# Deeper gather prefetch on the GpSimd queue and a later copy of the layer-0 shared operand

A Trainium2 kernel in raw Bass, reviewed for correctness before it was run.

## The reference

~~~python
import numpy as np
import jax
import jax.numpy as jnp
def _softmax(x, axis=-1):
    return jax.nn.softmax(x, axis=axis)
def _gelu(x):
    return jax.nn.gelu(x, approximate=True)
def _silu(x):
    return jax.nn.silu(x)
def _sigmoid(x):
    return jax.nn.sigmoid(x)
def _layernorm(x, axis=-1, eps=1e-05):
    m = jnp.mean(x, axis=axis, keepdims=True)
    v = jnp.var(x, axis=axis, keepdims=True)
    return (x - m) / jnp.sqrt(v + eps)
def _scatter_add(tgt, idx, src, axis=0):
    return tgt.at[idx].add(src)
def _segment_sum(src, seg, n):
    return jax.ops.segment_sum(src, seg, n)
kernel_name = 'mk_dlrm_tower_d1_rec_r8_4e9ac8'
def setup_inputs(seed: int=0):
    np.random.seed(seed)
    _w = jnp.asarray
    def _rec_inputs():
        import jax
        import jax.numpy as jnp
        _tk = jax.random.key(seed)
        dense_ctx = jax.random.normal(jax.random.fold_in(_tk, 190), (2048, 16), jnp.float32)
        ids = jnp.stack([jax.random.randint(jax.random.fold_in(_tk, 200 + f), (2048,), 0, v, jnp.int32) for f, v in enumerate([1250, 1250, 12500, 1250, 125000, 1000, 1250, 1250, 125000, 1250, 1250, 1250, 1000, 1250, 1250, 12500, 1000, 12500, 1250, 12500, 1250, 1250, 12500, 1250, 12500, 125000, 12500, 125000, 125000, 1000, 12500, 1250, 1000, 1250, 125000, 12500, 1000, 1250, 1250])], axis=1)
        tbl_0 = 0.05 * jax.random.normal(jax.random.fold_in(_tk, 500 + 0), (1250, 16), jnp.float32)
        tbl_1 = 0.05 * jax.random.normal(jax.random.fold_in(_tk, 500 + 1), (1250, 16), jnp.float32)
        tbl_2 = 0.05 * jax.random.normal(jax.random.fold_in(_tk, 500 + 2), (12500, 16), jnp.float32)
        tbl_3 = 0.05 * jax.random.normal(jax.random.fold_in(_tk, 500 + 3), (1250, 16), jnp.float32)
        tbl_4 = 0.05 * jax.random.normal(jax.random.fold_in(_tk, 500 + 4), (125000, 16), jnp.float32)
        tbl_5 = 0.05 * jax.random.normal(jax.random.fold_in(_tk, 500 + 5), (1000, 16), jnp.float32)
        tbl_6 = 0.05 * jax.random.normal(jax.random.fold_in(_tk, 500 + 6), (1250, 16), jnp.float32)
        tbl_7 = 0.05 * jax.random.normal(jax.random.fold_in(_tk, 500 + 7), (1250, 16), jnp.float32)
        tbl_8 = 0.05 * jax.random.normal(jax.random.fold_in(_tk, 500 + 8), (125000, 16), jnp.float32)
        tbl_9 = 0.05 * jax.random.normal(jax.random.fold_in(_tk, 500 + 9), (1250, 16), jnp.float32)
        tbl_10 = 0.05 * jax.random.normal(jax.random.fold_in(_tk, 500 + 10), (1250, 16), jnp.float32)
        tbl_11 = 0.05 * jax.random.normal(jax.random.fold_in(_tk, 500 + 11), (1250, 16), jnp.float32)
        tbl_12 = 0.05 * jax.random.normal(jax.random.fold_in(_tk, 500 + 12), (1000, 16), jnp.float32)
        tbl_13 = 0.05 * jax.random.normal(jax.random.fold_in(_tk, 500 + 13), (1250, 16), jnp.float32)
        tbl_14 = 0.05 * jax.random.normal(jax.random.fold_in(_tk, 500 + 14), (1250, 16), jnp.float32)
        tbl_15 = 0.05 * jax.random.normal(jax.random.fold_in(_tk, 500 + 15), (12500, 16), jnp.float32)
        tbl_16 = 0.05 * jax.random.normal(jax.random.fold_in(_tk, 500 + 16), (1000, 16), jnp.float32)
        tbl_17 = 0.05 * jax.random.normal(jax.random.fold_in(_tk, 500 + 17), (12500, 16), jnp.float32)
        tbl_18 = 0.05 * jax.random.normal(jax.random.fold_in(_tk, 500 + 18), (1250, 16), jnp.float32)
        tbl_19 = 0.05 * jax.random.normal(jax.random.fold_in(_tk, 500 + 19), (12500, 16), jnp.float32)
        tbl_20 = 0.05 * jax.random.normal(jax.random.fold_in(_tk, 500 + 20), (1250, 16), jnp.float32)
        tbl_21 = 0.05 * jax.random.normal(jax.random.fold_in(_tk, 500 + 21), (1250, 16), jnp.float32)
        tbl_22 = 0.05 * jax.random.normal(jax.random.fold_in(_tk, 500 + 22), (12500, 16), jnp.float32)
        tbl_23 = 0.05 * jax.random.normal(jax.random.fold_in(_tk, 500 + 23), (1250, 16), jnp.float32)
        tbl_24 = 0.05 * jax.random.normal(jax.random.fold_in(_tk, 500 + 24), (12500, 16), jnp.float32)
        tbl_25 = 0.05 * jax.random.normal(jax.random.fold_in(_tk, 500 + 25), (125000, 16), jnp.float32)
        tbl_26 = 0.05 * jax.random.normal(jax.random.fold_in(_tk, 500 + 26), (12500, 16), jnp.float32)
        tbl_27 = 0.05 * jax.random.normal(jax.random.fold_in(_tk, 500 + 27), (125000, 16), jnp.float32)
        tbl_28 = 0.05 * jax.random.normal(jax.random.fold_in(_tk, 500 + 28), (125000, 16), jnp.float32)
        tbl_29 = 0.05 * jax.random.normal(jax.random.fold_in(_tk, 500 + 29), (1000, 16), jnp.float32)
        tbl_30 = 0.05 * jax.random.normal(jax.random.fold_in(_tk, 500 + 30), (12500, 16), jnp.float32)
        tbl_31 = 0.05 * jax.random.normal(jax.random.fold_in(_tk, 500 + 31), (1250, 16), jnp.float32)
        tbl_32 = 0.05 * jax.random.normal(jax.random.fold_in(_tk, 500 + 32), (1000, 16), jnp.float32)
        tbl_33 = 0.05 * jax.random.normal(jax.random.fold_in(_tk, 500 + 33), (1250, 16), jnp.float32)
        tbl_34 = 0.05 * jax.random.normal(jax.random.fold_in(_tk, 500 + 34), (125000, 16), jnp.float32)
        tbl_35 = 0.05 * jax.random.normal(jax.random.fold_in(_tk, 500 + 35), (12500, 16), jnp.float32)
        tbl_36 = 0.05 * jax.random.normal(jax.random.fold_in(_tk, 500 + 36), (1000, 16), jnp.float32)
        tbl_37 = 0.05 * jax.random.normal(jax.random.fold_in(_tk, 500 + 37), (1250, 16), jnp.float32)
        tbl_38 = 0.05 * jax.random.normal(jax.random.fold_in(_tk, 500 + 38), (1250, 16), jnp.float32)
        _rk = jax.random.fold_in(_tk, 7)
        W_top1 = 0.0606339 * jax.random.normal(jax.random.fold_in(_tk, 801), (272, 512), jnp.float32)
        W_top2 = 0.0441942 * jax.random.normal(jax.random.fold_in(_tk, 802), (512, 256), jnp.float32)
        W_top3 = 0.0625 * jax.random.normal(jax.random.fold_in(_tk, 803), (256, 1), jnp.float32)
        b_top1 = jnp.zeros((512,), jnp.float32)
        b_top2 = jnp.zeros((256,), jnp.float32)
        return (dense_ctx, ids, tbl_0, tbl_1, tbl_2, tbl_3, tbl_4, tbl_5, tbl_6, tbl_7, tbl_8, tbl_9, tbl_10, tbl_11, tbl_12, tbl_13, tbl_14, tbl_15, tbl_16, tbl_17, tbl_18, tbl_19, tbl_20, tbl_21, tbl_22, tbl_23, tbl_24, tbl_25, tbl_26, tbl_27, tbl_28, tbl_29, tbl_30, tbl_31, tbl_32, tbl_33, tbl_34, tbl_35, tbl_36, tbl_37, tbl_38, W_top1, b_top1, W_top2, b_top2, W_top3)
    dense_ctx, ids, tbl_0, tbl_1, tbl_2, tbl_3, tbl_4, tbl_5, tbl_6, tbl_7, tbl_8, tbl_9, tbl_10, tbl_11, tbl_12, tbl_13, tbl_14, tbl_15, tbl_16, tbl_17, tbl_18, tbl_19, tbl_20, tbl_21, tbl_22, tbl_23, tbl_24, tbl_25, tbl_26, tbl_27, tbl_28, tbl_29, tbl_30, tbl_31, tbl_32, tbl_33, tbl_34, tbl_35, tbl_36, tbl_37, tbl_38, W_top1, b_top1, W_top2, b_top2, W_top3 = _rec_inputs()
    def _L0_rec_setup():
        import jax, jax.numpy as jnp
        import numpy as np
        B, F0, D = (256, 39, 16)
        LAYER_SIZES = [128, 128, 128]
        key = jax.random.key(seed)
        ks = jax.random.split(key, 1 + 2 * len(LAYER_SIZES))
        inputs = jax.random.normal(ks[0], (B, F0, D), dtype=jnp.float32)
        out = {'inputs': inputs}
        field_nums = [F0]
        for i, size in enumerate(LAYER_SIZES):
            fk = field_nums[-1]
            fan_in = F0 * fk
            scale = np.sqrt(2.0 / (fan_in + size)).astype(np.float32)
            out[f'w{i}'] = jax.random.normal(ks[1 + 2 * i], (F0, fk, size), dtype=jnp.float32) * scale
            out[f'b{i}'] = jnp.zeros((size,), dtype=jnp.float32)
            field_nums.append(size // 2)
        return out
    _L0_rec_all = _L0_rec_setup()
    _L0_rec_in = {k: v for k, v in _L0_rec_all.items() if k in ('w0', 'w1', 'w2', 'b0', 'b1', 'b2')}
    del _L0_rec_all
    return {'dense_ctx': dense_ctx, 'ids': ids, 'tbl_0': tbl_0, 'tbl_1': tbl_1, 'tbl_2': tbl_2, 'tbl_3': tbl_3, 'tbl_4': tbl_4, 'tbl_5': tbl_5, 'tbl_6': tbl_6, 'tbl_7': tbl_7, 'tbl_8': tbl_8, 'tbl_9': tbl_9, 'tbl_10': tbl_10, 'tbl_11': tbl_11, 'tbl_12': tbl_12, 'tbl_13': tbl_13, 'tbl_14': tbl_14, 'tbl_15': tbl_15, 'tbl_16': tbl_16, 'tbl_17': tbl_17, 'tbl_18': tbl_18, 'tbl_19': tbl_19, 'tbl_20': tbl_20, 'tbl_21': tbl_21, 'tbl_22': tbl_22, 'tbl_23': tbl_23, 'tbl_24': tbl_24, 'tbl_25': tbl_25, 'tbl_26': tbl_26, 'tbl_27': tbl_27, 'tbl_28': tbl_28, 'tbl_29': tbl_29, 'tbl_30': tbl_30, 'tbl_31': tbl_31, 'tbl_32': tbl_32, 'tbl_33': tbl_33, 'tbl_34': tbl_34, 'tbl_35': tbl_35, 'tbl_36': tbl_36, 'tbl_37': tbl_37, 'tbl_38': tbl_38, 'W_top1': W_top1, 'b_top1': b_top1, 'W_top2': W_top2, 'b_top2': b_top2, 'W_top3': W_top3, 'L0_rec_w0': _L0_rec_in['w0'], 'L0_rec_w1': _L0_rec_in['w1'], 'L0_rec_w2': _L0_rec_in['w2'], 'L0_rec_b0': _L0_rec_in['b0'], 'L0_rec_b1': _L0_rec_in['b1'], 'L0_rec_b2': _L0_rec_in['b2']}
def reference(dense_ctx, ids, tbl_0, tbl_1, tbl_2, tbl_3, tbl_4, tbl_5, tbl_6, tbl_7, tbl_8, tbl_9, tbl_10, tbl_11, tbl_12, tbl_13, tbl_14, tbl_15, tbl_16, tbl_17, tbl_18, tbl_19, tbl_20, tbl_21, tbl_22, tbl_23, tbl_24, tbl_25, tbl_26, tbl_27, tbl_28, tbl_29, tbl_30, tbl_31, tbl_32, tbl_33, tbl_34, tbl_35, tbl_36, tbl_37, tbl_38, W_top1, b_top1, W_top2, b_top2, W_top3, L0_rec_w0, L0_rec_w1, L0_rec_w2, L0_rec_b0, L0_rec_b1, L0_rec_b2):
    import jax
    import jax.numpy as jnp
    def _L0_rec_ref(inputs, w0, w1, w2, b0, b1, b2):
        import jax, jax.numpy as jnp
        import numpy as np
        B, F0, D = (256, 39, 16)
        LAYER_SIZES = [128, 128, 128]
        x0 = inputs
        xk = inputs
        params = [(w0, b0), (w1, b1), (w2, b2)]
        n_layers = len(params)
        direct = []
        for idx, (W, b) in enumerate(params):
            z = jnp.einsum('bhd,bkd,hks->bsd', x0, xk, W) + b[None, :, None]
            z = jax.nn.relu(z)
            if idx != n_layers - 1:
                half = z.shape[1] // 2
                xk = z[:, :half, :]
                direct.append(z[:, half:, :])
            else:
                direct.append(z)
        logit = jnp.sum(jnp.concatenate(direct, axis=1), axis=-1)
        return logit
    e = jnp.stack([tbl_0[ids[:, 0]], tbl_1[ids[:, 1]], tbl_2[ids[:, 2]], tbl_3[ids[:, 3]], tbl_4[ids[:, 4]], tbl_5[ids[:, 5]], tbl_6[ids[:, 6]], tbl_7[ids[:, 7]], tbl_8[ids[:, 8]], tbl_9[ids[:, 9]], tbl_10[ids[:, 10]], tbl_11[ids[:, 11]], tbl_12[ids[:, 12]], tbl_13[ids[:, 13]], tbl_14[ids[:, 14]], tbl_15[ids[:, 15]], tbl_16[ids[:, 16]], tbl_17[ids[:, 17]], tbl_18[ids[:, 18]], tbl_19[ids[:, 19]], tbl_20[ids[:, 20]], tbl_21[ids[:, 21]], tbl_22[ids[:, 22]], tbl_23[ids[:, 23]], tbl_24[ids[:, 24]], tbl_25[ids[:, 25]], tbl_26[ids[:, 26]], tbl_27[ids[:, 27]], tbl_28[ids[:, 28]], tbl_29[ids[:, 29]], tbl_30[ids[:, 30]], tbl_31[ids[:, 31]], tbl_32[ids[:, 32]], tbl_33[ids[:, 33]], tbl_34[ids[:, 34]], tbl_35[ids[:, 35]], tbl_36[ids[:, 36]], tbl_37[ids[:, 37]], tbl_38[ids[:, 38]]], axis=1)
    z = _L0_rec_ref(e, L0_rec_w0, L0_rec_w1, L0_rec_w2, L0_rec_b0, L0_rec_b1, L0_rec_b2)
    z = z.reshape(z.shape[0], -1)
    h = jnp.concatenate([z, dense_ctx], axis=1)
    h = jnp.maximum(h @ W_top1 + b_top1, 0.0)
    h = jnp.maximum(h @ W_top2 + b_top2, 0.0)
    y = h @ W_top3
    return y
_drawn_inputs = setup_inputs
def setup_inputs(seed=0):
    import zlib
    import numpy as np
    out = dict(_drawn_inputs(seed))
    spreads = {'b_top1': (0.0, 2.0),
     'b_top2': (0.0, 2.0),
     'L0_rec_b0': (0.0, 0.339),
     'L0_rec_b1': (0.0, 0.527),
     'L0_rec_b2': (0.0, 0.8)}
    factors = {'tbl_0': 8.0,
     'tbl_1': 8.0,
     'tbl_2': 8.0,
     'tbl_3': 8.0,
     'tbl_4': 8.0,
     'tbl_5': 8.0,
     'tbl_6': 8.0,
     'tbl_7': 8.0,
     'tbl_8': 8.0,
     'tbl_9': 8.0,
     'tbl_10': 8.0,
     'tbl_11': 8.0,
     'tbl_12': 8.0,
     'tbl_13': 8.0,
     'tbl_14': 8.0,
     'tbl_15': 8.0,
     'tbl_16': 8.0,
     'tbl_17': 8.0,
     'tbl_18': 8.0,
     'tbl_19': 8.0,
     'tbl_20': 8.0,
     'tbl_21': 8.0,
     'tbl_22': 8.0,
     'tbl_23': 8.0,
     'tbl_24': 8.0,
     'tbl_25': 8.0,
     'tbl_26': 8.0,
     'tbl_27': 8.0,
     'tbl_28': 8.0,
     'tbl_29': 8.0,
     'tbl_30': 8.0,
     'tbl_31': 8.0,
     'tbl_32': 8.0,
     'tbl_33': 8.0,
     'tbl_34': 8.0,
     'tbl_35': 8.0,
     'tbl_36': 8.0,
     'tbl_37': 8.0,
     'tbl_38': 8.0,
     'L0_rec_w0': 8.0,
     'L0_rec_w1': 6.25,
     'L0_rec_w2': 4.662,
     'dense_ctx': 8.0}
    for name, (base, spread) in spreads.items():
        noise = np.random.default_rng([zlib.crc32(name.encode()), seed]).standard_normal(out[name].shape)
        drawn = base * np.exp(spread * noise) if base else spread * noise
        out[name] = jnp.asarray(drawn.astype(out[name].dtype))
    for name, factor in factors.items():
        out[name] = (out[name] * factor).astype(out[name].dtype)
    return out
~~~

## The kernel before

This version passed the check below.

~~~python
from contextlib import ExitStack
import concourse.bass as bass
import concourse.mybir as mybir
import numpy as np
B, F, D = 2048, 39, 16
S, H = 128, 64
N = B * D
CB = 32
CN = CB * D
CHUNKS = B // CB
FG = 128 // CB
GATHERS = -(-F // FG)
LAST_FG = F - (FG - 1) * GATHERS
SHIFTS = (F + 1) // 2
JT = 3
T0 = -(-SHIFTS // JT)
LAST0 = (SHIFTS - JT * (T0 - 1)) * F
XROWS = F + SHIFTS - 1
TK = -(-F // 2)
G0, GK = -(-T0 // 2), TK // 2
PAIR = 2
STORES = -(-F // GATHERS) + -(-(XROWS - F) // GATHERS)
WHOLE, BY_POOL, BY_DVE = "whole", "low parts by GpSimd", "low parts by VectorE"
KINDS = {
    0: [BY_POOL, BY_DVE, BY_POOL, WHOLE],
    1: [WHOLE, BY_POOL, BY_DVE, BY_POOL, WHOLE, BY_POOL, WHOLE, BY_DVE, BY_POOL, WHOLE],
}
KINDS[2] = KINDS[1]
WHOLE_SLOTS, POOL_SLOTS, SPLIT_SLOTS = 3, 2, 5
AFTER, OUT2, XA, OUT0 = 9, 5, 2, 5
T1, T2 = 512, 256
CTX = 16
MB = 512
STAGED = {0: 0, 1: T0, 2: T0 + TK}
TURNED = T0 + 2 * TK
ALL_TILES = TURNED + T0
class Group:
    def __init__(self, stage, chunk, g, counts):
        total = T0 if stage == 0 else TK
        self.stage, self.chunk, self.g, self.kind = stage, chunk, g, KINDS[stage][g]
        self.tiles = range(PAIR * g, min(PAIR * (g + 1), total))
        self.ends_layer = self.tiles[-1] == total - 1
        self.rows = 128 if stage else (LAST0 if self.ends_layer else JT * F)
        self.split = self.kind != WHOLE
        self.n = counts["all"]
        self.k = counts["split"]
        self.of_kind = counts[self.kind]
        counts["all"] += 1
        counts["split"] += self.split
        counts[self.kind] += 1
        self.slot = self.of_kind % {WHOLE: WHOLE_SLOTS, BY_POOL: POOL_SLOTS, BY_DVE: 1}[self.kind]
        self.split_slot = self.k % SPLIT_SLOTS
def plan():
    counts = dict.fromkeys(("all", "split", WHOLE, BY_POOL, BY_DVE), 0)
    order = [(0, 0)]
    for c in range(CHUNKS):
        order += [(1, c)] + [(0, c + 1)] * (c + 1 < CHUNKS) + [(2, c)]
    return {(stage, c): [Group(stage, c, g, counts) for g in range(len(KINDS[stage]))]
            for stage, c in order}
PLAN = plan()
EVERY = [g for gs in PLAN.values() for g in gs]
SPLITS = [g for g in EVERY if g.split]
WHOLES = [g for g in EVERY if not g.split]
LIKE = 2
PER = {"all": sum(map(len, KINDS.values())),
       "split": sum(k != WHOLE for ks in KINDS.values() for k in ks),
       BY_POOL: sum(k == BY_POOL for ks in KINDS.values() for k in ks),
       BY_DVE: sum(k == BY_DVE for ks in KINDS.values() for k in ks)}
assert (PER["all"] - PER["split"]) % WHOLE_SLOTS == 0
assert PER[BY_POOL] % POOL_SLOTS == 0 and PER["split"] % SPLIT_SLOTS == 0
WHOLE_TILE, SPLIT_TILE = {}, {}
for _stage in range(3):
    for _group in PLAN[_stage, 0]:
        for _t in _group.tiles:
            _to = SPLIT_TILE if _group.split else WHOLE_TILE
            _to[_stage, _t] = len(_to)
def tower(nc, table, ids, row_base, ctx_t, staged, wt1, wt1c, wt2, cols, out):
    f32, f32r, i32 = mybir.dt.float32, mybir.dt.float32r, mybir.dt.int32
    ALU, ACT, AX = mybir.AluOpType, mybir.ActivationFunctionType, mybir.AxisListType
    x0_dram = nc.dram_tensor("x0_rows", (XROWS, N), f32, kind="Internal").ap()
    feats_dram = nc.dram_tensor("feats_all", (128, 2, B), f32, kind="Internal").ap()
    with ExitStack() as stack:
        def sb(name, shape, dt=f32):
            return stack.enter_context(nc.sbuf_tensor(name, shape, dt))
        def bank(name, banks=1):
            return stack.enter_context(nc.psum_tensor(name, [128, banks * 512], f32))
        def sem(name):
            return stack.enter_context(nc.semaphore(name))
        w_whole = sb("w_whole", [128, len(WHOLE_TILE), S])
        w_high = sb("w_high", [128, len(SPLIT_TILE), S], f32r)
        w_low = sb("w_low", [128, len(SPLIT_TILE), S], f32r)
        cols_sb = sb("cols_sb", [128, 3 + T1 // 128 + 2 * (T2 // 128)])
        bias = [cols_sb[:, i:i + 1] for i in range(3)]
        bt1 = [cols_sb[:, 3 + i:4 + i] for i in range(4)]
        bt2 = [cols_sb[:, 7 + i:8 + i] for i in range(2)]
        wt3 = [cols_sb[:, 9 + i:10 + i] for i in range(2)]
        row_base_sb = sb("row_base_sb", [128, GATHERS], i32)
        ids_sb = [sb(f"ids{i}", [128, GATHERS], i32) for i in range(2)]
        index = [sb(f"index{i}", [128, GATHERS], i32) for i in range(2)]
        rows_sb = [sb(f"rows{i}", [128, GATHERS * D]) for i in range(2)]
        xh = [sb(f"xh{i}", [128, TK, CN]) for i in range(2)]
        xa = sb("xa", [JT * F, CN])
        xb = sb("xb", [JT * F, T0, CN])
        prod_whole = sb("prod_whole", [128, WHOLE_SLOTS, PAIR, CN])
        prod_pool = sb("prod_pool", [128, POOL_SLOTS, PAIR, CN])
        high = sb("high", [128, SPLIT_SLOTS, PAIR, CN], f32r)
        low = sb("low", [128, SPLIT_SLOTS, PAIR, CN], f32r)
        direct = sb("direct", [128, CN])
        last = sb("last", [128, CN])
        chunk_feats = [sb(f"chunk_feats{i}", [128, 2, CB]) for i in range(2)]
        stage_sb = xh[1][:, :, :].rearrange("p t n -> p (t n)")[:, 0:ALL_TILES * S].rearrange(
            "p (t s) -> p t s", s=S)
        flat = xh[0][:, :, :].rearrange("p t n -> p (t n)")
        n1, n2 = T1 // 128, T2 // 128
        wt1_sb = flat[:, 0:2 * T1].rearrange("p (i n) -> p i n", n=T1)
        wt2_sb = flat[:, 1024:1024 + n1 * T2].rearrange("p (i n) -> p i n", n=T2)
        wt1c_sb = flat[0:CTX, 2048:2048 + T1]
        ctx_sb = flat[0:CTX, 2560:2560 + B]
        feats = flat[:, 4608:4608 + 2 * B].rearrange("p (i b) -> p i b", b=B)
        h1 = xh[1][:, 0:n1, :]
        h2 = xh[1][:, n1:n1 + n2, :]
        y_sb = xh[1][0:1, 8:8 + B // MB, :]
        z = [bank(f"z{i}") for i in range(3)]
        xk = [bank("x1"), bank("x2")]
        xa_ps = bank("xa_ps")
        prod_dve = bank("prod_dve", PAIR)
        prod_dve_v = prod_dve[:, :].rearrange("p (i n) -> p i n", n=CN)
        mlp = [prod_dve[:, 0:512], prod_dve[:, 512:1024], xa_ps[:, :]]
        staged_loaded = [sem(f"staged{i}_loaded") for i in range(3)]
        cols_loaded = sem("cols_loaded")
        mlp_loaded = sem("mlp_loaded")
        w0_summed = sem("w0_summed")
        w_rounded = sem("w_rounded")
        w_ready = sem("w_ready")
        pads_cleared = sem("pads_cleared")
        ids_loaded = [sem(f"ids_loaded{i}") for i in range(2)]
        base_loaded = sem("base_loaded")
        index_ready = sem("index_ready")
        gather_begun = sem("gather_begun")
        gathered = [sem(f"gathered{i}") for i in range(2)]
        stored = [sem(f"stored{i}") for i in range(2)]
        xh_loaded = [sem(f"xh_loaded{i}") for i in range(2)]
        x0_loaded = sem("x0_loaded")
        xa_copied = sem("xa_copied")
        products_ready = sem("products_ready")
        high_ready = sem("high_ready")
        low_by_pool = sem("low_by_pool")
        low_by_dve = sem("low_by_dve")
        products_used = sem("products_used")
        relu_done = [sem(f"relu{i}_done") for i in range(3)]
        direct_summed = sem("direct_summed")
        feats_stored = [sem(f"feats_stored{i}") for i in range(2)]
        feats_loaded = [sem(f"feats_loaded{i}") for i in range(B // MB)]
        last_summed = sem("last_summed")
        hidden1_done = sem("hidden1_done")
        hidden1_relu = sem("hidden1_relu")
        hidden2_done = sem("hidden2_done")
        hidden2_relu = sem("hidden2_relu")
        y_done = sem("y_done")
        y_copied = sem("y_copied")
        y_stored = sem("y_stored")
        def groups(stage, c):
            return PLAN[stage, c if isinstance(c, int) else LIKE + (stage == 0)]
        def count(c, group, value, per):
            if isinstance(c, int):
                return value
            return (c - group.chunk) * PER[per] + value
        def wait_count(engine, semaphore, c, group, value, per):
            if value > 0:
                engine.wait_ge(semaphore, count(c, group, value, per))
        def wait_made(engine, stage, c):
            group = groups(stage, c)[-1]
            wait_count(engine, products_ready, c, group, group.n + 1, "all")
        def over_chunks(engine, step):
            step(0, 0)
            step(1, 1)
            with engine.Fori(1, CHUNKS // 2 - 1) as i:
                step(2 * i, 0)
                step(2 * i + 1, 1)
            step(CHUNKS - 2, 0)
            step(CHUNKS - 1, 1)
        firsts = [g for stage in range(3) for g in PLAN[stage, 0]]
        N_GROUPS, N_SPLIT = len(firsts), sum(g.split for g in firsts)
        def weight_tiles(g):
            n = len(g.tiles)
            to = (SPLIT_TILE if g.split else WHOLE_TILE)[g.stage, g.tiles[0]]
            at = STAGED[g.stage] + g.tiles[0]
            return slice(to, to + n), stage_sb[:, at:at + n, :]
        block = stack.enter_context(nc.Block())
        @block.sync
        def _(sp):
            def load_ids(c, p):
                sp.dma_start(ids_sb[p][:, :], ids[bass.ds(c * 128, 128), :]).then_inc(ids_loaded[p], 16)
            def store_rows(c, p):
                sp.wait_ge(gathered[p], 8 * GATHERS * (c - p) + 16 * GATHERS)
                col = x0_dram[:, bass.ds(c * CN, CN)]
                for again in range(2):
                    for g in range(FG):
                        f0 = g * GATHERS
                        n = min(GATHERS, (XROWS - F if again else F) - f0)
                        if n > 0:
                            src = rows_sb[p][g * CB:(g + 1) * CB, 0:n * D]
                            dst = col[again * F + f0:again * F + f0 + n, :]
                            sp.dma_start(dst.rearrange("f (b d) -> b f d", d=D),
                                         src.rearrange("b (f d) -> b f d", d=D)
                                         ).then_inc(stored[p], 16)
            def load_pairs(c):
                col = x0_dram[:, bass.ds(c * CN, CN)]
                for jj in range(JT):
                    n = (SHIFTS - jj + JT - 1) // JT
                    at = slice(jj * F, (jj + 1) * F)
                    sp.dma_start(xa[at, :], col[0:F, :]).then_inc(x0_loaded, 16)
                    step = col.ap[0][0]
                    shifted = bass.AP(tensor=col.tensor, offset=col.offset + jj * step,
                                      ap=[[step, F], [JT * step, n], [1, CN]])
                    sp.dma_start(xb[at, 0:n, :], shifted).then_inc(x0_loaded, 16)
            def load_fields(c, p):
                col = x0_dram[:, bass.ds(c * CN, CN)]
                step = col.ap[0][0]
                for hh in range(2):
                    n = (F + 1 - hh) // 2
                    spread = bass.AP(tensor=col.tensor, offset=col.offset + hh * step,
                                     ap=[[0, H], [2 * step, n], [1, CN]])
                    sp.dma_start(xh[p][hh * H:(hh + 1) * H, 0:n, :], spread).then_inc(xh_loaded[p], 16)
            def store_feats(c, p):
                sp.wait_ge(direct_summed, c + 1)
                sp.wait_ge(last_summed, c + 1)
                sp.dma_start(feats_dram[:, :, bass.ds(c * CB, CB)],
                             chunk_feats[p][:, :, :]).then_inc(feats_stored[p], 16)
            def chunk(c, p):
                known = isinstance(c, int)
                store_rows(c, p)
                if not known or c + 2 < CHUNKS:
                    sp.wait_ge(index_ready, c + 1)
                    load_ids(c + 2, p)
                sp.wait_ge(stored[p], 8 * STORES * (c - p) + 16 * STORES)
                if not known or c >= 1:
                    wait_made(sp, 0, c - 1)
                load_pairs(c)
                if not known or c >= 2:
                    wait_made(sp, 2, c - 2)
                elif c == 1:
                    sp.wait_ge(pads_cleared, 2)
                load_fields(c, p)
                if not known or c >= 2:
                    store_feats(c - 2, p)
            load_ids(0, 0)
            sp.dma_start(row_base_sb[:, :], row_base).then_inc(base_loaded, 16)
            load_ids(1, 1)
            for i, (at, n) in enumerate([(0, T0), (TURNED, T0), (T0, TK), (T0 + TK, TK)]):
                sp.dma_start(stage_sb[:, at:at + n, :], staged[:, at:at + n, :]
                             ).then_inc(staged_loaded[max(i - 1, 0)], 16)
            sp.dma_start(cols_sb[:, :], cols).then_inc(cols_loaded, 16)
            over_chunks(sp, chunk)
            wait_made(sp, 2, CHUNKS - 2)
            for dst, src in ((wt1_sb, wt1), (wt2_sb, wt2), (wt1c_sb, wt1c), (ctx_sb, ctx_t)):
                sp.dma_start(dst, src).then_inc(mlp_loaded, 16)
            for c in range(CHUNKS - 2, CHUNKS):
                store_feats(c, c % 2)
            for p in range(2):
                sp.wait_ge(feats_stored[p], 16 * CHUNKS // 2)
            for m in range(B // MB):
                at = slice(m * MB, (m + 1) * MB)
                sp.dma_start(feats[:, :, at], feats_dram[:, :, at]).then_inc(feats_loaded[m], 16)
            sp.wait_ge(y_copied, B // MB)
            sp.dma_start(out.rearrange("(m b) o -> o m b", b=MB), y_sb).then_inc(y_stored, 16)
            sp.wait_ge(y_stored, 16)
        @block.gpsimd
        def _(pool):
            def begin_gather(c, p):
                pool.wait_ge(ids_loaded[p], 8 * (c - p) + 16)
                pool.tensor_tensor(index[p][:, :], ids_sb[p][:, :], row_base_sb[:, :],
                                   ALU.add).then_inc(index_ready, 1)
                if not isinstance(c, int) or c >= 2:
                    pool.wait_ge(stored[p], 8 * STORES * (c - p))
                pool.wait_ge(index_ready, c + 1)
                pool.sem_inc(gather_begun, 1)
            def gather(p, j):
                n = CB * (FG if j < LAST_FG else FG - 1)
                pool.indirect_dma_start(
                    rows_sb[p][0:n, j * D:(j + 1) * D], None, table,
                    bass.IndirectOffsetOnAxis(ap=index[p][0:n, j:j + 1], axis=0),
                ).then_inc(gathered[p], 16)
            def chunk(c, p):
                known = isinstance(c, int)
                ahead = not known or c + 2 < CHUNKS
                left = list(range(GATHERS)) if ahead else []
                if ahead:
                    begin_gather(c + 2, p)
                stages = [(1, c), (0, c + 1), (2, c)]
                if known and c == CHUNKS - 1:
                    stages.pop(1)
                mine = [(g, at) for s, at in stages for g in groups(s, at) if g.kind == BY_POOL]
                for i, (g, at) in enumerate(mine):
                    low_parts(g, at)
                    for _ in range(-(-len(left) // (len(mine) - i))):
                        gather(p, left.pop(0))
            def low_parts(g, c):
                wait_count(pool, high_ready, c, g, g.k + 1, "split")
                n = len(g.tiles)
                pool.tensor_tensor(
                    low[0:g.rows, g.split_slot, 0:n, :], prod_pool[0:g.rows, g.slot, 0:n, :],
                    high[0:g.rows, g.split_slot, 0:n, :].bitcast(f32), ALU.subtract,
                ).then_inc(low_by_pool, 1)
            pool.memset(xh[0][H:128, TK - 1, :], 0.0).then_inc(pads_cleared, 1)
            pool.wait_ge(pads_cleared, 1)
            pool.wait_ge(base_loaded, 16)
            for c in range(2):
                begin_gather(c, c)
                for j in range(GATHERS):
                    gather(c, j)
            pool.wait_ge(w_ready, N_SPLIT)
            pool.wait_ge(w_rounded, N_GROUPS)
            pool.memset(xh[1][H:128, TK - 1, :], 0.0).then_inc(pads_cleared, 1)
            pool.wait_ge(pads_cleared, 2)
            for g in groups(0, 0):
                if g.kind == BY_POOL:
                    low_parts(g, 0)
            over_chunks(pool, chunk)
        @block.vector
        def _(dve):
            def low_parts(g, c):
                wait_count(dve, high_ready, c, g, g.k + 1, "split")
                n = len(g.tiles)
                dve.tensor_tensor(
                    low[0:g.rows, g.split_slot, 0:n, :], prod_dve_v[0:g.rows, 0:n, :],
                    high[0:g.rows, g.split_slot, 0:n, :].bitcast(f32), ALU.subtract,
                ).then_inc(low_by_dve, 1)
            def products(stage, c, spread, shared, after=None):
                owed = None
                for g in groups(stage, c):
                    if g.kind == WHOLE:
                        into = prod_whole[:, g.slot, :, :]
                        if g.of_kind >= WHOLE_SLOTS:
                            wait_count(dve, products_used, c, g,
                                       WHOLES[g.of_kind - WHOLE_SLOTS].n + 1, "all")
                    elif g.kind == BY_POOL:
                        into = prod_pool[:, g.slot, :, :]
                        wait_count(dve, low_by_pool, c, g, g.of_kind - POOL_SLOTS + 1, BY_POOL)
                    else:
                        into = prod_dve_v
                        wait_count(dve, low_by_dve, c, g, g.of_kind, BY_DVE)
                    n = len(g.tiles)
                    t = slice(g.tiles[0], g.tiles[0] + n)
                    dve.tensor_tensor(
                        into[0:g.rows, 0:n, :], spread[0:g.rows, t, :],
                        shared[0:g.rows, :].unsqueeze(1).broadcast_to([g.rows, n, CN]), ALU.mult,
                    ).then_inc(products_ready, 1)
                    if owed:
                        low_parts(owed, c)
                    owed = g if g.kind == BY_DVE else None
                    if g.g == AFTER and after:
                        after()
                assert not owed
            def sum_over_d(into, src, done):
                dve.tensor_reduce(into, src[:, :].rearrange("p (b d) -> p b d", d=D),
                                  axis=AX.X, op=ALU.add).then_inc(done, 1)
            def sum_last(c, p):
                dve.wait_ge(relu_done[2], c + 1)
                sum_over_d(chunk_feats[p][:, 1, :], last, last_summed)
            def sum_direct(c, p):
                dve.wait_ge(relu_done[1], 3 * c + 3)
                if not isinstance(c, int) or c >= 2:
                    dve.wait_ge(feats_stored[p], 8 * (c - p))
                sum_over_d(chunk_feats[p][:, 0, :], direct, direct_summed)
            def layer0(c):
                dve.wait_ge(x0_loaded, (c + 1) * 2 * JT * 16)
                dve.wait_ge(xa_copied, c + 1)
                products(0, c, xb, xa_ps)
            def chunk(c, p):
                dve.wait_ge(xh_loaded[p], 16 * (c - p) + 32)
                dve.wait_ge(relu_done[0], 3 * c + 2)
                begun = isinstance(c, int) and c == 0
                products(1, c, xh[p], xk[0], None if begun else lambda: sum_last(c - 1, 1 - p))
                if not (isinstance(c, int) and c == CHUNKS - 1):
                    layer0(c + 1)
                dve.wait_ge(relu_done[1], 3 * c + 2)
                products(2, c, xh[p], xk[1], lambda: sum_direct(c, p))
            dve.wait_ge(staged_loaded[0], 32)
            dve.tensor_tensor(stage_sb[:, 0:T0, :], stage_sb[:, 0:T0, :],
                              stage_sb[:, TURNED:TURNED + T0, :], ALU.add).then_inc(w0_summed, 1)
            for i, g in enumerate(firsts):
                if g.split:
                    to, src = weight_tiles(g)
                    dve.wait_ge(w_rounded, i + 1)
                    dve.tensor_tensor(w_low[:, to, :], src, w_high[:, to, :].bitcast(f32),
                                      ALU.subtract).then_inc(w_ready, 1)
            dve.wait_ge(pads_cleared, 1)
            layer0(0)
            over_chunks(dve, chunk)
            sum_last(CHUNKS - 1, 1)
            for m in range(B // MB):
                dve.wait_ge(y_done, m + 1)
                dve.tensor_copy(y_sb[:, m, :], mlp[2][0:1, :]).then_inc(y_copied, 1)
        @block.tensor
        def _(pe):
            def contract(stage, c):
                if not (isinstance(c, int) and c == 0):
                    pe.wait_ge(relu_done[stage], (1 if stage == 2 else 3) * c)
                for g in groups(stage, c):
                    def mm(weights, table, src, i, is_last=False):
                        t = g.tiles[i]
                        return pe.matmul(
                            z[stage][:, :], weights[0:g.rows, table[stage, t], :],
                            src[0:g.rows, i, :], start=t == 0 and weights is not w_low and src is not lows,
                            stop=g.ends_layer and is_last)
                    every = range(len(g.tiles))
                    lows = None
                    if g.kind == WHOLE:
                        wait_count(pe, products_ready, c, g, g.n + 1, "all")
                        src = prod_whole[:, g.slot, :, :]
                        for i in every:
                            done = mm(w_whole, WHOLE_TILE, src, i, i == every[-1])
                    else:
                        wait_count(pe, high_ready, c, g, g.k + 1, "split")
                        highs = high[:, g.split_slot, :, :]
                        lows = low[:, g.split_slot, :, :]
                        for i in every:
                            mm(w_high, SPLIT_TILE, highs, i)
                            mm(w_low, SPLIT_TILE, highs, i)
                        made = low_by_pool if g.kind == BY_POOL else low_by_dve
                        wait_count(pe, made, c, g, g.of_kind + 1, g.kind)
                        for i in every:
                            done = mm(w_high, SPLIT_TILE, lows, i, i == every[-1])
                    done.then_inc(products_used, 1)
            def chunk(c, p):
                contract(1, c)
                if not (isinstance(c, int) and c == CHUNKS - 1):
                    contract(0, c + 1)
                contract(2, c)
            pe.wait_ge(w_ready, sum(g.split for g in PLAN[0, 0]))
            pe.wait_ge(w_rounded, G0)
            contract(0, 0)
            pe.wait_ge(w_ready, N_SPLIT)
            pe.wait_ge(w_rounded, N_GROUPS)
            over_chunks(pe, chunk)
            pe.wait_ge(mlp_loaded, 64)
            pe.wait_ge(cols_loaded, 16)
            for m in range(B // MB):
                at = slice(m * MB, (m + 1) * MB)
                pe.wait_ge(feats_loaded[m], 16)
                for j in range(n1):
                    k = n1 * m + j
                    if k >= 2:
                        pe.wait_ge(hidden1_relu, k - 1)
                    if m and j < 2:
                        pe.wait_ge(hidden2_relu, n2 * m - 1 + j)
                    js = slice(j * 128, (j + 1) * 128)
                    acc = mlp[k % 2]
                    pe.matmul(acc, wt1_sb[:, 0, js], feats[:, 0, at], start=True, stop=False)
                    pe.matmul(acc, wt1_sb[:, 1, js], feats[:, 1, at], start=False, stop=False)
                    pe.matmul(acc, wt1c_sb[:, js], ctx_sb[:, at], start=False,
                              stop=True).then_inc(hidden1_done, 1)
                pe.wait_ge(hidden1_relu, n1 * (m + 1))
                for j in range(n2):
                    js = slice(j * 128, (j + 1) * 128)
                    for i in range(n1):
                        mm = pe.matmul(mlp[j], wt2_sb[:, i, js], h1[:, i, :],
                                       start=i == 0, stop=i == n1 - 1)
                    mm.then_inc(hidden2_done, 1)
                pe.wait_ge(hidden2_relu, n2 * (m + 1))
                if m:
                    pe.wait_ge(y_copied, m)
                for i in range(n2):
                    mm = pe.matmul(mlp[2][0:1, :], wt3[i], h2[:, i, :], start=i == 0, stop=i == n2 - 1)
                mm.then_inc(y_done, 1)
        @block.scalar
        def _(act):
            def layer_out(stage, c):
                end = groups(stage, c)[-1]
                wait_count(act, products_used, c, end, end.n + 1, "all")
                begun = isinstance(c, int) and c == 0
                if stage == 2:
                    if not begun:
                        act.wait_ge(last_summed, c)
                    act.activation(last[:, :], z[2][:, :], ACT.Relu,
                                   bias=bias[2]).then_inc(relu_done[2], 1)
                    return
                if not begun:
                    wait_made(act, stage + 1, c - 1)
                feed = slice(0, H) if stage == 0 else slice(H, 128)
                leave = slice(H, 128) if stage == 0 else slice(0, H)
                for half in (slice(0, H), slice(H, 128)):
                    act.activation(xk[stage][half, :], z[stage][feed, :], ACT.Relu,
                                   bias=bias[stage][feed, :]).then_inc(relu_done[stage], 1)
                if stage == 0 and not begun:
                    act.wait_ge(direct_summed, c)
                act.activation(direct[leave, :], z[stage][leave, :], ACT.Relu,
                               bias=bias[stage][leave, :]).then_inc(relu_done[stage], 1)
            def copy_xa(c):
                act.wait_ge(x0_loaded, (c + 1) * 2 * JT * 16)
                if not (isinstance(c, int) and c == 0):
                    wait_made(act, 0, c - 1)
                act.activation(xa_ps[0:JT * F, :], xa[:, :], ACT.Copy).then_inc(xa_copied, 1)
            def round_group(g, c):
                wait_count(act, products_ready, c, g, g.n + 1, "all")
                if g.k >= SPLIT_SLOTS:
                    wait_count(act, products_used, c, g, SPLITS[g.k - SPLIT_SLOTS].n + 1, "all")
                n = len(g.tiles)
                src = prod_pool[:, g.slot, :, :] if g.kind == BY_POOL else prod_dve_v
                act.activation(high[0:g.rows, g.split_slot, 0:n, :], src[0:g.rows, 0:n, :],
                               ACT.Copy).then_inc(high_ready, 1)
            def round_stage(stage, c, between=()):
                between = dict(between)
                for i, g in enumerate(g for g in groups(stage, c) if g.split):
                    round_group(g, c)
                    if i in between:
                        between[i]()
            def chunk(c, p):
                final = isinstance(c, int) and c == CHUNKS - 1
                begun = isinstance(c, int) and c == 0
                during1 = {}
                if not begun:
                    during1[OUT2] = lambda: layer_out(2, c - 1)
                if not final:
                    during1[XA] = lambda: copy_xa(c + 1)
                round_stage(1, c, during1)
                if not final:
                    round_stage(0, c + 1)
                layer_out(1, c)
                round_stage(2, c, {} if final else {OUT0: lambda: layer_out(0, c + 1)})
            act.wait_ge(w0_summed, 1)
            for g in firsts:
                if g.g == 0 and g.stage:
                    act.wait_ge(staged_loaded[g.stage], 16)
                to, src = weight_tiles(g)
                act.activation((w_high if g.split else w_whole)[:, to, :], src,
                               ACT.Copy).then_inc(w_rounded, 1)
            act.wait_ge(cols_loaded, 16)
            copy_xa(0)
            round_stage(0, 0)
            layer_out(0, 0)
            over_chunks(act, chunk)
            layer_out(2, CHUNKS - 1)
            for m in range(B // MB):
                for j in range(n1):
                    k = n1 * m + j
                    act.wait_ge(hidden1_done, k + 1)
                    if m and j == 0:
                        act.wait_ge(hidden2_done, n2 * m)
                    act.activation(h1[:, j, :], mlp[k % 2], ACT.Relu,
                                   bias=bt1[j]).then_inc(hidden1_relu, 1)
                for j in range(n2):
                    act.wait_ge(hidden2_done, n2 * m + j + 1)
                    if m and j == 0:
                        act.wait_ge(y_done, m)
                    act.activation(h2[:, j, :], mlp[j], ACT.Relu,
                                   bias=bt2[j]).then_inc(hidden2_relu, 1)
def kernel(**inputs):
    import concourse.bacc as bacc
    from concourse.bass_utils import run_bass_kernel_spmd
    a = {k: np.ascontiguousarray(np.asarray(v)) for k, v in inputs.items()}
    w0 = a["L0_rec_w0"]
    w0a = np.zeros((128, T0, S), w0.dtype)
    w0b = np.zeros((128, T0, S), w0.dtype)
    first = np.arange(F)
    for j in range(SHIFTS):
        second = (first + j) % F
        at = slice(j % JT * F, (j % JT + 1) * F)
        w0a[at, j // JT] = w0[first, second]
        if j:
            w0b[at, j // JT] = w0[second, first]
    def by_fields(w):
        tiles = np.zeros((2 * TK, H, w.shape[2]), w.dtype)
        tiles[:F] = w
        return np.ascontiguousarray(tiles.reshape(TK, 2 * H, w.shape[2]).transpose(1, 0, 2))
    def by_128(m):
        return np.ascontiguousarray(m.reshape(-1, 128, m.shape[1]).transpose(1, 0, 2))
    turned = np.r_[H:S, 0:H]
    wt1 = a["W_top1"]
    cols = np.concatenate(
        [a["L0_rec_b0"].reshape(1, S), a["L0_rec_b1"][turned].reshape(1, S),
         a["L0_rec_b2"].reshape(1, S), a["b_top1"].reshape(-1, 128), a["b_top2"].reshape(-1, 128),
         a["W_top3"].reshape(-1, 128)]).T
    ids = np.zeros((CHUNKS, CB, FG * GATHERS), a["ids"].dtype)
    ids[:, :, :F] = a["ids"].reshape(CHUNKS, CB, F)
    ids = ids.reshape(CHUNKS, CB, FG, GATHERS).transpose(0, 2, 1, 3).reshape(CHUNKS * 128, GATHERS)
    tables = [a[f"tbl_{f}"] for f in range(F)]
    begins = np.zeros(FG * GATHERS, a["ids"].dtype)
    begins[:F] = np.cumsum([0] + [len(t) for t in tables[:-1]])
    row_base = np.repeat(begins.reshape(FG, GATHERS), CB, axis=0)
    arrays = {
        "table": np.concatenate(tables),
        "ids": np.ascontiguousarray(ids),
        "row_base": row_base,
        "ctx_t": np.ascontiguousarray(a["dense_ctx"].T),
        "staged": np.concatenate([w0a, by_fields(a["L0_rec_w1"][:, :, turned]),
                                  by_fields(a["L0_rec_w2"]), w0b], axis=1),
        "wt1": by_128(np.concatenate([wt1[H:2 * H], wt1[0:H], wt1[2 * H:4 * H]])),
        "wt1c": np.ascontiguousarray(wt1[4 * H:]),
        "wt2": by_128(a["W_top2"]),
        "cols": np.ascontiguousarray(cols),
    }
    nc = bacc.Bacc("TRN2", target_bir_lowering=False, num_devices=1)
    dram = {k: nc.dram_tensor(k, v.shape, mybir.dt.from_np(v.dtype), kind="ExternalInput").ap()
            for k, v in arrays.items()}
    out = nc.dram_tensor("out", (B, 1), mybir.dt.float32, kind="ExternalOutput").ap()
    tower(nc, *dram.values(), out)
    r = run_bass_kernel_spmd(nc, [arrays], core_ids=[0])
    return r.results[0]["out"]
~~~

## The change

The change issues the embedding gathers one chunk earlier. While chunk c is computed, GpSimd gathers the rows of chunk c + 3 into the other row buffer, and chunk 0 also gathers chunk 2 to fill the pipeline. `begin_gather` moves from the top of the chunk to just before the first gather, so the low-part subtractions that the other engines need go first. ScalarE's copy of `xa` into PSUM moves from after the third to after the fifth rounded group of layer 1, which gives the loads behind it more time.

~~~diff
--- before.py
+++ after.py
@@ -26,9 +26,9 @@
     1: [WHOLE, BY_POOL, BY_DVE, BY_POOL, WHOLE, BY_POOL, WHOLE, BY_DVE, BY_POOL, WHOLE],
 }
 KINDS[2] = KINDS[1]
 WHOLE_SLOTS, POOL_SLOTS, SPLIT_SLOTS = 3, 2, 5
-AFTER, OUT2, XA, OUT0 = 9, 5, 2, 5
+AFTER, OUT2, XA, OUT0 = 9, 5, 4, 5
 T1, T2 = 512, 256
 CTX = 16
 MB = 512
 STAGED = {0: 0, 1: T0, 2: T0 + TK}
@@ -282,20 +282,23 @@
                     bass.IndirectOffsetOnAxis(ap=index[p][0:n, j:j + 1], axis=0),
                 ).then_inc(gathered[p], 16)
             def chunk(c, p):
                 known = isinstance(c, int)
-                ahead = not known or c + 2 < CHUNKS
-                left = list(range(GATHERS)) if ahead else []
-                if ahead:
-                    begin_gather(c + 2, p)
+                gathers = [(c + 3, 1 - p)] if not known or c + 3 < CHUNKS else []
+                if known and c == 0:
+                    gathers.insert(0, (2, 0))
+                left = [(at, q, j) for at, q in gathers for j in range(GATHERS)]
                 stages = [(1, c), (0, c + 1), (2, c)]
                 if known and c == CHUNKS - 1:
                     stages.pop(1)
                 mine = [(g, at) for s, at in stages for g in groups(s, at) if g.kind == BY_POOL]
                 for i, (g, at) in enumerate(mine):
                     low_parts(g, at)
                     for _ in range(-(-len(left) // (len(mine) - i))):
-                        gather(p, left.pop(0))
+                        at, q, j = left.pop(0)
+                        if j == 0:
+                            begin_gather(at, q)
+                        gather(q, j)
             def low_parts(g, c):
                 wait_count(pool, high_ready, c, g, g.k + 1, "split")
                 n = len(g.tiles)
                 pool.tensor_tensor(
~~~

## The check

The check is the build for the chip, then a run in the instruction-level simulator with its race detector on. The run must end, and the outputs must be finite and agree with the reference within bounds. The ways it can end:

A. it passes
B. a data race: two accesses to the same memory (SBUF, PSUM or DRAM) that nothing orders, a PSUM bank conflict among them
C. a semaphore race: a wait that different increments can meet, or an increment or clear that is not ordered with a wait and can change what the wait sees
D. deadlock or hang: instructions wait on each other for ever, whether the build finds the cycle, the simulator stops, or the run times out
E. NaN or inf turns up in an output or on the way
F. wrong values: finite, but they differ from the reference by more than the check allows
G. a read of memory that was never written or still holds another tile's data, or an access out of bounds
H. the build refuses the kernel: no space, an operand or instruction that the hardware rules do not allow, or a check of the builder such as low-precision accumulation
I. the chip stops the program with an error

## The review, before the run

**Trips and counts of the gather pipeline (least trust).** `over_chunks` runs `step(0, 0)`, `step(1, 1)`, `Fori(1, 31)` with i = 1..30, then `step(62, 0)` and `step(63, 1)`. The loop body therefore covers c = 2..61.

The guard is `gathers = [(c + 3, 1 - p)] if not known or c + 3 < CHUNKS else []`. In the loop c is not an int, so `not known` always lets the gather through. The old distance of 2 made that safe, because the last loop chunk asked for 61 + 2 = 63. Now c = 61 asks for chunk 64 with q = 0, and chunks end at 63.

`begin_gather(64, 0)` executes `pool.wait_ge(ids_loaded[p], 8 * (c - p) + 16)`, which is 8 * 64 + 16 = 528. `ids_loaded[0]` gets 16 per even chunk. SP loads ids 0 and 1 up front, then `load_ids(c + 2, p)` for c = 0..61, so the last even chunk is 62. That is 32 loads and a final value of 512. Nothing else increments the semaphore, so the wait can never be met.

GpSimd stops there after one `low_parts` of chunk 61.
- VectorE fills the second and third GpSimd products of layer 1, then waits on `low_by_pool` for the fourth.
- TensorE waits for the second low part.
- ScalarE waits for the fourth product in `round_group`.
- SP waits in `store_feats(60, 0)` for `last_summed`, which comes after group 9 of the stalled layer.

This is the unsatisfiable semaphore wait that the Trainium skill's "Debugging Trainium Hangs" lists first among kernel-level causes.

**Earlier trips.** For c = 0, `left` holds 20 gathers over 10 groups, two each. Chunk 2 begins at i = 0 and chunk 3 at i = 5. Chunk 1 asks for chunk 4, and loop chunks give one gather per group. The order is 0, 1, 2, 3, ..., so `index_ready` ≥ c + 1 still names chunk c. The rebinding of `at` happens after `low_parts(g, at)` and is harmless.

**Circular waits before c = 61.** In chunk c, `begin_gather(c + 3)` needs SP to have reached its chunk c + 1. SP's chunk c needs layer-0 products of c - 1, layer-2 products of c - 2 and `last_summed` of c - 2. VectorE finishes all of these before chunk c's first product, so no cycle exists.

**`index[q]` and `ids_sb[q]`.** `load_ids(c + 3)` follows SP's wait on `gathered` for chunk c + 1. The `ids_loaded` wait therefore orders the new index write after the older gathers' reads. SP's `sp.wait_ge(index_ready, c + 1)` protects `ids_sb`. Safe.

**`rows_sb[q]`.** `pool.wait_ge(stored[p], 8 * STORES * (c - p))` with STORES = 6 gives 96 for chunk 3, which is all six stores of chunk 1. Safe. `gathered[q]` gains 160 per chunk, and two chunks never overlap on it.

**XA = 4.** Layer 1 has six split groups, so indices 4 and 5 both occur and the copy runs once per chunk. `copy_xa(c + 1)` still waits on `x0_loaded` and on the layer-0 products of c before it writes `xa_ps`. VectorE still waits on `xa_copied`. OUT2 comes one group later. No new bank conflict and no cycle.

**Product slots and z banks.** Their waits are untouched. `low_by_pool` order per chunk is still layer 1, layer 0 of c + 1, layer 2.

**Shapes, numerics, build rules.** No operand, dtype or allocation changes. The arithmetic matches the earlier version. The out-of-range chunk never reaches an index or a gather, because the wait stands before the `tensor_tensor`.

Chances: A 2%, B 1%, C 1%, D 94%, E 0%, F 0%, G 1%, H 1%, I 0%.
Forecast: D

## The result

The version deadlocked.

~~~text
DeadlockException: Deadlock detected!
simulate(): machine quiescent with 11 timeline(s) still parked — deadlock:
  core 0 I-1173: parked on SemWait { wait: SyncWait { sync_type: semaphore, id: 124, ant_name: Some("low_by_pool"), wait_mode: sem_ge_reg, wait_value: None, wait_reg: Some("DVE_tmp_1170") }, receive_overhead_ns: 7 }
  core 0 I-1175: parked on DeviceAcquire { device: Engine { engine: DVE, component: WAIT_STAGE }, role: OTHER, parts: DeviceParts { mask: 65535, mode: 0 } }
  core 0 I-2032: parked on DeviceAcquire { device: Engine { engine: PE, component: WAIT_STAGE }, role: OTHER, parts: DeviceParts { mask: 65535, mode: 0 } }
  core 0 I-2032: parked on SemWait { wait: SyncWait { sync_type: semaphore, id: 124, ant_name: Some("low_by_pool"), wait_mode: sem_ge_reg, wait_value: None, wait_reg: Some("PE_tmp_2029") }, receive_overhead_ns: 29 }
  core 0 I-2033: parked on DeviceAcquire { device: Engine { engine: PE, component: WAIT_STAGE }, role: OTHER, parts: DeviceParts { mask: 65535, mode: 0 } }
  core 0 I-2035: parked on DeviceAcquire { device: Engine { engine: PE, component: WAIT_STAGE }, role: OTHER, parts: DeviceParts { mask: 65535, mode: 0 } }
  core 0 I-291: parked on SemWait { wait: SyncWait { sync_type: semaphore, id: 137, ant_name: Some("last_summed"), wait_mode: sem_ge_imm, wait_value: Some(61), wait_reg: None }, receive_overhead_ns: 0 }
  core 0 I-2968: parked on SemWait { wait: SyncWait { sync_type: semaphore, id: 122, ant_name: Some("products_ready"), wait_mode: sem_ge_reg, wait_value: None, wait_reg: Some("Activation_tmp_2965") }, receive_overhead_ns: 4 }
  core 0 I-668: parked on SemWait { wait: SyncWait { sync_type: semaphore, id: 109, ant_name: Some("ids_loaded0"), wait_mode: sem_ge_reg, wait_value: None, wait_reg: Some("Pool_tmp_665") }, receive_overhead_ns: 35 }
  core 0 I-670: parked on DeviceAcquire { device: Engine { engine: Pool, component: WAIT_STAGE }, role: OTHER, parts: DeviceParts { mask: 65535, mode: 0 } }
  The program has branches, so an instruction said to be still to come may never run.
  Core 0: PL is stuck at I-668 (TensorTensor, kernel.py:272): ids_loaded0 (Sem109) is 512 and must be >= 528. Everything found on this core that adds to it has run; SP I-151 (DMACopy, kernel.py:193) is the last in program order.
  Core 0: ACT is stuck at I-2968 (EventSemaphore, just before kernel.py:504): products_ready (Sem122) is 1476 and must be >= 1477. DVE I-977 (TensorTensor, kernel.py:348) adds 1 on each pass of its loop, and DVE is stuck in that loop at I-1173; 91 more instructions would add to it.
[cut]
~~~

## The repair

A later version passed the same check. Against the failing version:

~~~diff
--- before.py
+++ after.py
@@ -171,14 +171,14 @@
         def wait_made(engine, stage, c):
             group = groups(stage, c)[-1]
             wait_count(engine, products_ready, c, group, group.n + 1, "all")
-        def over_chunks(engine, step):
+        def over_chunks(engine, step, tail=2):
             step(0, 0)
             step(1, 1)
-            with engine.Fori(1, CHUNKS // 2 - 1) as i:
+            with engine.Fori(1, (CHUNKS - tail) // 2) as i:
                 step(2 * i, 0)
                 step(2 * i + 1, 1)
-            step(CHUNKS - 2, 0)
-            step(CHUNKS - 1, 1)
+            for c in range(CHUNKS - tail, CHUNKS):
+                step(c, c % 2)
         firsts = [g for stage in range(3) for g in PLAN[stage, 0]]
         N_GROUPS, N_SPLIT = len(firsts), sum(g.split for g in firsts)
         def weight_tiles(g):
@@ -319,7 +319,7 @@
             for g in groups(0, 0):
                 if g.kind == BY_POOL:
                     low_parts(g, 0)
-            over_chunks(pool, chunk)
+            over_chunks(pool, chunk, tail=4)
         @block.vector
         def _(dve):
             def low_parts(g, c):
~~~

## Which parts matter

Each of these was run through the same check:

- only the part of the repair at lines 174 to 181 (from `def over_chunks(engine, step):`) of the failing version: deadlocked, as before

## Why

**The fault.** The gather distance grew from 2 to 3, but on GpSimd only the last two chunks are still unrolled after the loop. `over_chunks` runs chunks 0 and 1, then `engine.Fori(1, CHUNKS // 2 - 1)`, then chunks 62 and 63. With `CHUNKS` = 64 the loop body covers c = 2 to 61.

Inside that body c is not a Python int. In `gathers = [(c + 3, 1 - p)] if not known or c + 3 < CHUNKS else []` the test `not known` then lets every trip gather. At distance 2 the last loop trip asked for 61 + 2 = 63, which exists. At distance 3 it asks for chunk 64, which does not.

**The arithmetic of the message.** For chunk 64 and q = 0, `pool.wait_ge(ids_loaded[p], 8 * (c - p) + 16)` asks for 528. SP raises `ids_loaded0` by 16 for each even chunk 0 to 62. That is 32 loads, or 512. The tool prints the same pair: `ids_loaded0 (Sem109) is 512 and must be >= 528`. It adds that everything found that adds to it has run.

**How the other engines stop.** In GpSimd's code for chunk 61, the order is: first `low_parts`, then `begin_gather(64, 0)`, then the second `low_parts`. Before chunk 61, `low_by_pool` stands at 2 + 61 * 10 = 612, and the first low part makes it 613.

- TensorE, at the second GpSimd group of layer 1, needs 614. That increment lies behind GpSimd's stuck wait.
- VectorE, before the product of the fourth GpSimd group (group 8), also needs 614 to reuse a slot of `prod_pool`.
- ScalarE needs that product. Chunk 61 starts at group number 4 + 61 * 24 = 1468, so group 8 is number 1476. Its wait asks for 1477 and finds 1476, as printed.
- SP is already in chunk 62, in `store_feats(60, 0)`. It waits for `last_summed` of 61, which VectorE gives only after group 9 of chunk 61.

There is no cycle at the root. One wait can never be met, and the rest follow from it.

**The repair.** `over_chunks` takes a `tail`, and GpSimd calls it with `tail=4`. Its loop becomes `Fori(1, 30)`, which covers c = 2 to 59, and chunks 60 to 63 are unrolled with c known.

Chunk 60 still gathers 63. For that, `ids_loaded[1]` must reach 8 * 62 + 16 = 512, which the 32 odd loads give. At chunk 61, `c + 3 < CHUNKS` is now evaluated and false, so nothing is asked for. Three unrolled chunks would serve the distance, but the loop steps in pairs, so the tail is four.

This cures the fault: the request for a missing chunk is gone, while every low part and every real gather remains.

**Which lines count.** The helper alone, at lines 174 to 181, deadlocked as before. With the default `tail=2` and the GpSimd call unchanged, it runs the same chunks. The call with `tail=4` decides. By the code that call cannot stand alone, since the old helper takes no `tail` (not run).

The other four engines keep the default and cover the same chunks as before. The repair leaves `XA` at 4, and that version passed, so the moved copy played no part.

## On a chip

Yes: the wait asks for a count that no instruction in the program can bring, so a chip would hang as well (not run there). This rests on the counts in the code and on the Trainium skill's "Debugging Trainium Hangs", which lists unsatisfiable semaphore waits among the causes of a kernel hang.

## The review in hindsight

The review was right in letter and cause. The deciding step was to fix the loop's range first ("The loop body therefore covers c = 2..61") and then put its last value into the new distance, giving chunk 64. It closed the case by counting both sides of one wait: 528 asked, "32 loads and a final value of 512". The tool printed those two numbers.

Its account of the secondary stops also held. VectorE and TensorE appear on `low_by_pool`, ScalarE on `products_ready`, and SP on `last_summed` with wait value 61, as it had said for `store_feats(60, 0)`. It cleared the `XA` move, and the repaired version, which keeps it, passed. No real flaw shows in the review.

## What to carry to other kernels

When a prefetch distance grows in a loop whose counter is a runtime value, recount the peeled trips at the end. A guard written as `not known or c + k < CHUNKS` does no bounds check inside the loop. Put the loop's last trip into the new index, then compare the semaphore value it waits for with the total that all increments can give. If the loop advances in pairs, round the peeled tail up until the loop is left with whole pairs, and confirm that the engine that prefetches really uses it.
